# A change to a kernel

A Trainium2 kernel in Tile for eight cores. Each change is traced through the code before it is run; then its result is given, and at the end why.

## The inputs

From the reference program:

~~~python
kernel_name = 'mk_adj_resnorm_d2_adj_r2_b83687'
~~~

The reference program's inputs, by name, type and shape, before any split over the cores:

~~~text
x: bfloat16 [16, 512, 128]
adj: bfloat16 [16, 512, 512]
L0_gnn_w_se: bfloat16 [3, 128]
L0_gnn_b_se: bfloat16 [3]
L0_gnn_conv1_w: bfloat16 [128, 128, 1]
L0_gnn_bn1_g: bfloat16 [128]
L0_gnn_bn1_b: bfloat16 [128]
L0_gnn_bn1_m: bfloat16 [128]
L0_gnn_bn1_v: bfloat16 [128]
L0_gnn_conv2_w: bfloat16 [128, 128, 17]
L0_gnn_bn2_g: bfloat16 [128]
L0_gnn_bn2_b: bfloat16 [128]
L0_gnn_bn2_m: bfloat16 [128]
L0_gnn_bn2_v: bfloat16 [128]
L0_gnn_w_msg: bfloat16 [128, 128]
L0_gnn_b_msg: bfloat16 [128]
L0_gnn_w_ih: bfloat16 [384, 256]
L0_gnn_b_ih: bfloat16 [384]
L0_gnn_w_hh: bfloat16 [384, 128]
L0_gnn_b_hh: bfloat16 [384]
L1_gnn_W: bfloat16 [128, 128]
L1_gnn_bW: bfloat16 [128]
L1_gnn_wai: bfloat16 [1, 128]
L1_gnn_bai: bfloat16 [1]
L1_gnn_waj: bfloat16 [1, 128]
L1_gnn_baj: bfloat16 [1]
~~~

## The kernel

This version passes the check below. Parts that the changes do not touch are left out, as marked.

~~~python
import concourse.tile as tile
from concourse import bass, mybir
from concourse.libnrt import ArmIdentity, fabric_of
AF = mybir.ActivationFunctionType
OP = mybir.AluOpType
ET = mybir.EngineType
BF = mybir.dt.bfloat16
I16 = mybir.dt.int16
F32 = mybir.dt.float32
F32R = mybir.dt.float32r
ALL = ("core_a", "core_b", "hbm")
NB, N, D, TAPS, PAD = 2, 512, 128, 17, 8
MASK_NEG, SINK_NEG = -9000000000000000.0, -1000000000.0
def input_shard_spec():
    return {"x": (ALL, None, None), "adj": (ALL, None, None)}
class Bank:
    def __init__(self, shape, dt, name):
        self.shape, self.dt, self.name = shape, dt, name
        self.users, self.ap, self.spare = 0, None, 0
class Step:
    def __init__(self, ways, reads, writes, bias, lag):
        self.tilt, self.hold, self.pick = 0, 0, -1
        self.ways, self.reads, self.writes, self.bias, self.lag = ways, reads, writes, bias, lag
        self.eng, self.cost, self.fn = ways[0]
        self.deps, self.succ = {}, []
        self.banks = [k for k in reads if isinstance(k, Bank)]
class Plan:
    LAT = {("PE", "PE"): 0, ("V", "V"): 127, ("A", "A"): 142, ("G", "G"): 98, ("G", "V"): 80, ("V", "G"): 190, ("V", "A"): 128,
           ("A", "V"): 152, ("A", "G"): 70, ("V", "PE"): 150, ("A", "PE"): 155}
    def __init__(self):
        self.steps, self.seen_w, self.seen_r, self.bias = [], {}, {}, 0
    def add(self, ways, reads=(), writes=(), lag=0):
        s = Step(ways, list(reads), list(writes), self.bias, lag)
        for k in s.reads:
            for w in self.seen_w.get(k, ()):
                s.deps[w] = True
        for k in s.writes:
            for r in self.seen_r.get(k, ()):
                s.deps[r] = True
            if isinstance(k, Bank):
                for w in self.seen_w.get(k, ()):
                    s.deps[w] = True
        for k in s.reads:
            self.seen_r.setdefault(k, []).append(s)
        for k in s.writes:
            if isinstance(k, Bank):
                self.seen_w[k] = [s]
                self.seen_r[k] = []
            else:
                self.seen_w.setdefault(k, []).append(s)
        for k in set(s.reads + s.writes):
            if isinstance(k, Bank):
                k.users += 1
        s.deps.pop(s, None)
        self.steps.append(s)
        return s
    def lat(self, a, b):
        return a.lag + self.LAT.get((a, b), 200 if a == "PE" else 170 if b == "PE" else 140)
    def order(self, arrivals, engine_free):
# ... lines 60 to 62 left out
        for s in steps:
            for d in s.deps:
                d.succ.append(s)
        for s in reversed(steps):
            s.rank = s.cost + max([s.lag + self.LAT.get((s.eng, t.eng), 150) + t.rank for t in s.succ], default=0)
        for s in steps:
            s.prio = s.rank + s.bias + s.tilt
            s.at = {}
            s.base = max([arrivals[k] for k in s.reads if k in arrivals], default=0)
            s.left = len(s.deps)
        left = {}
        for s in steps:
# ... lines 75 to 80 left out
        while todo:
            best = None
            for s in todo:
                need = [k for k in s.writes if isinstance(k, Bank) and k not in where]
                t0 = 0
                if need:
                    ok = [b for b in banks if b is not None]
                    if len(ok) <= max(k.spare for k in need):
                        continue
                    t0 = min(ok)
# ... lines 91 to 104 left out
            for k in need:
                i = min((b, i) for i, b in enumerate(banks) if b is not None)[1]
                banks[i] = None
                where[k] = i
                got.append((k, i))
            cost = w[1]
            if w[0] == "PE":
                tick = int((t + 1906) // 3413)
                cost *= 1.0 if ticks.get(tick - 1, 0) > 1570 else 1.62
                ticks[tick] = ticks.get(tick, 0) + w[1]
            end = t + cost
            free_at[w[0]] = end
            for k in s.banks:
                if k not in reader or reader[k][1] < end:
                    reader[k] = (w[0], end)
            end_all = max(end_all, end)
            out.append((s, w, t, got))
            todo.remove(s)
            for u in s.succ:
                for x in u.ways:
                    u.at[x[0]] = max(u.at.get(x[0], 0), end + s.lag + self.LAT.get((w[0], x[0]), 200 if w[0] == "PE" else 170 if x[0] == "PE" else 140))
                u.left -= 1
                if not u.left:
                    todo.append(u)
            for k in set(s.reads + s.writes):
                if isinstance(k, Bank):
                    left[k] -= 1
                    if not left[k]:
                        banks[where[k]] = end + 190
        assert len(out) == len(steps), "unplaced steps"
        return end_all, out
    def emit(self, order, alloc):
        for s, w, t, got in order:
            for k, i in got:
                k.ap = alloc(k, i)
            w[2]()
GH = "nmpT{}"
YH = "n{}"
GATE = (0, 0)
ONE_S = (1, 1)
ADD_M = (1, 1)
HALF = (1, 1)
ON_PE = (0, 1)
BIAS_Z = (0, 1)
SPLIT_Y = (0, 0)
TILT = [-337581, -337276, -336942, -336727, -346323, 163507, 165270, -191582, -257468, 136563, -296200, -248383, -245364, 141762, 90701, -241780, 38065, -258928, -133567, -242518, 108645, -217129, -409568, -250980, 58225, -245752, 113279, -245461, -267462, -244611, 49675, 35879, 82890, -131455, 54009, -122335, 41415, -312615, -12620, 71016, -255029, -7385, -208715, -220903, -330220, -200974, -324340, 118919, -322824, 98004, 101321, -204847, -342796, -321209, -388820, -298309, -348964, -240482, 1137, -165731, 55694, -222337, 70068, -263341, -149955, -247092, -350144, -219097, -286912, -348598, -156011, -353443, -246340, -286864, -248594, 92687, 110288, 114419, 24794, 36759, 36121, -250639, -291370, 4951, -396174, -133609, -118934, 25007, 80048, -166633, -130087, -385232, 105487, 34565, -307254, -3224, -138243, -230135, -238904, -125142, -140343, -364674, -247501, 78861, -174979, -234347, -7104, -233959, -268867, 86607, 6037, -35964, 111504, -320193, 101803, -237908, -322375, -321188, -233282, 25948, -4790, 7897, -129155, -155250, -113172, -218293, 1007, -151578, 113228, -24418, 91976, 109164, -121392, -267954, -267861, 7951, -266638, -160198, -150256, -313358, -160707, 115690, 116311, -240619, 113100, -24189, -134347, -296541, -154427, -119314, -403098, -292644, -291718, 135697, 107610, 6701, -285652, -114389, -359536, -292346, -323602, -161115, 42550, -213493, -220815, 116460, -119964, -174549, -353001, 106135, 99407, 47435, -2601, 22293, -180610, 9264, 35418, 109222, 91256, 6083, -360386, 124035, 56318, -211065, -359396, -291769, -163238, -160319, -163556, 93106, -207149, -361000, 121803, -306569, -157577, 155491, 110207, -310877, -455826, -229779, -454314, -40823, -277231, -198046, -107232, -210029, -204986, -14091, 175036, 66216, -249579, 176804, -16591, -246356, -246263, -369913, -191536, -253796, -141183, -237832, -292406, -153021, -138872, -242131, 82424, -91243, -259872, 113873, -25609, 104224, -238037, -279833, -279504, -389927, -423053, -295559, -413638, -259025, 17864, -313073, -153969, -237794, -388188, 81620, -319626, -279599, -416412, -232215, -254749, -179205, 52501, -247412, -99443, -234779, 48109, -333440, 144323, -316018, 161049, -280979, -315691, -315110, -402522, -254946, -234101, -205105, -224581, -184668, 25036, -162662, -299574, -286818, -203899, 174010, 130104, -168778, 35080, 348, -324344, -328105, 2450, -92179, 35166, -109033, -321777, -135479, -140573, 166456, -432658, -255727, 137525, 89197, -252604, -210988, -231658, 60823, 56669, -295170, 121701, -96534, -102588, 2182, -4842, 112701, 138048, 73659, 26442, 126465, 127388, -256748, 101637, -275439, -141604, -154202, -153916, 40392, -149292, -158891, -4052, -251109, 15618, -309730, -252619, 3185, 11655, -376366, -2946, -159107, 13148, -306556, -267286, -158095, 127243, -144245, 110281, -290507, -6972, 110482, -250248, -374184, -203391, -248480, 106121, -199443, 100531, 24286, -63481, -364756, -298961, -63995, -274640, -256843, -136039, -119084, 22568, -11475, 108916, -236671, 11446, -167302, -111724, -419348, -421639, 12861, -253481, -165668, -157892, 101315, -11978, -262065, 67308, -239171, -253797, -11812, 77552, -220014, -247080, -325622, 6564, 48864, -246338, 19838, -96311, 83400, -296342, -237977, -231924, -429541, -236835, 14759, -419257, -171961, -212988, -108216, -83041, -169077, -173568, -177972, -238293, -225789, -262771, -266017, -300597, 140255, -195113, 155842, 46718, 50712, -311317, -162617, 47155, 146801, -326467, 30172, -397877, -391502, 31750, -260157, -151646, 52515, -241210, -321721, -277816, -249635, 47634, -273777, 28969, 37409, 44740, -279664, 99015, -275258, -146006, -300737, -243520, -396940, -345845, 134232, -270288, -240460, 78077, 48739, -200473, 135185, -379624, -267679, 44908, 208532, 50672, 45241, -256651, 54752, -344624, 38113, 49834, -250683, 102569, -268039, 6519, -168031, 104307, -19051, -310394, -148592, -127763, -311012]
HOLD = [-29, 197, -283, 0, 0, 376, 1166, 633, 0, 392, 546, 1250, 596, 69, 121, 243, 127, 0, 880, -780, 0, -336, 233, 0, 270, 227, 0, 0, 821, 313, 0, 0, 0, -61, 0, 0, 0, 576, 0, 0, 581, 433, 0, 173, 0, 0, 0, 461, 6, 308, 0, 0, 394, -247, 240, -97, 466, 0, -273, 0, 0, -67, 2251, -176, 486, 108, 50, 63, -185, 251, 301, 0, 456, 149, -143, 97, 594, 830, 0, 0, 0, 938, 0, 16, 78, 585, -182, 0, 479, 590, 0, 931, 514, 0, 591, -205, 94, -202, 0, 0, 87, 741, 933, 563, -38, -101, -197, -30, -263, -23, 23, 0, -100, -211, -1382, 0, 0, -72, -173, -85, -550, -75, 1618, 0, 0, 0, 43, 187, -52, 6, 44, 109, 0, -258, 174, 38, 32, 23, 177, -1500, 0, 0, -180, -83, -146, -154, 57, 0, -43, -238, 0, -644, -121, -84, 625, -1105, -1161, 65, 509, -393, 425, 265, 0, 254, 0, 0, -263, 0, 0, 231, 270, 0, 84, 357, 627, 318, 354, -1500, -1500, -1342, 851, -567, 141, -227, 342, -683, 0, 0, 404, 0, -71, 0, 52, 401, 208, 253, 203, 0, 427, 411, 442, 441, 880, 929, 1236, 266, 366, 518, 0, 1402, -1500, 18, 985, 528, 808, 547, 79, -1486, -177, -194, 0, -1158, 60, -522, -118, 376, -501, 0, -44, 135, 398, 489, 0, 457, 0, 0, 360, -125, -381, 1278, 0, -28, 265, 1198, 56, 423, 570, 0, 0, 0, 0, 286, -275, 441, 0, -18, 213, 0, 73, 0, 0, 0, -274, 1095, -344, -265, 380, 0, 339, 1366, 181, 451, 352, 300, -278, 944, 0, -546, 370, 969, -374, -564, 13, -207, -75, 508, 542, 547, 1707, 58, 0, 732, 933, -250, 381, -98, -198, -230, 47, 0, 30, 0, 0, 51, 320, -368, 376, 328, 0, 386, 0, 0, 347, 952, 901, 0, -338, 943, 869, 176, 0, 357, -322, 0, -272, 23, -342, -135, 718, 771, 401, 0, 0, 263, 486, 0, -217, 502, 1289, 1254, 0, 170, 387, 0, 0, 338, -399, -330, 169, 474, -556, 91, 281, 524, -164, 11, 476, 51, -394, 28, -254, 471, 608, -425, 219, -922, 19, 454, 262, 0, 0, -269, -320, 0, 587, 456, -1500, 0, 0, 876, 216, 46, -135, -303, 264, 0, -1500, -192, -271, 490, 321, -180, 415, -320, 253, 0, 0, 0, 0, 0, 0, 0, 498, 970, 898, -379, 510, 213, 556, 172, 463, 345, 0, 105, 378, 0, 833, -329, 0, 915, 133, -334, 0, 502, 7, 258, 0, 398, 127, -365, -1500, 0, 0, 0, 0, -183, -70, 1411, 1142, 364, 308, 0, 1, 727, 0, 397, 69, 330, 734, -380, 410, -1307, -1474, 49, -1092, 0, 98, 0, -20, 0, 0, 0, 1859, 1918, 1377, 1823]
PICK = [-1, -1, -1, -1, 0, 1, -1, -1, -1, 0, -1, -1, -1, -1, -1, 1, -1, -1, -1, -1, -1, -1, -1, -1, -1, -1, -1, -1, -1, -1, -1, 0, -1, 0, -1, 1, -1, -1, -1, -1, -1, -1, -1, -1, -1, -1, -1, -1, -1, 1, -1, 0, -1, -1, 1, -1, -1, -1, -1, -1, -1, -1, -1, -1, -1, 1, 1, -1, -1, 1, -1, -1, -1, -1, -1, -1, 0, -1, -1, -1, 0, -1, -1, -1, -1, -1, -1, -1, -1, -1, -1, -1, -1, -1, -1, -1, -1, -1, -1, -1, -1, 1, -1, -1, 0, -1, -1, -1, -1, -1, -1, -1, -1, -1, -1, -1, -1, -1, -1, -1, -1, -1, 0, -1, -1, 1, 1, -1, -1, -1, -1, -1, -1, -1, -1, -1, -1, -1, -1, -1, -1, -1, -1, -1, -1, -1, -1, -1, -1, 0, -1, -1, -1, -1, -1, -1, -1, -1, -1, -1, -1, 0, 1, -1, -1, -1, -1, -1, 1, -1, -1, -1, -1, -1, 0, -1, 1, -1, -1, -1, -1, -1, -1, -1, -1, -1, -1, -1, -1, -1, -1, -1, -1, -1, -1, -1, -1, -1, -1, -1, 1, -1, 0, -1, -1, 0, 0, -1, -1, 1, -1, -1, -1, -1, -1, -1, -1, 0, 1, -1, -1, 0, 1, -1, -1, -1, 0, -1, -1, 0, -1, -1, -1, -1, 0, -1, 0, -1, 1, 1, 0, -1, -1, -1, -1, -1, -1, -1, -1, -1, -1, 0, -1, -1, -1, -1, 0, -1, -1, -1, 1, -1, -1, -1, -1, -1, 1, -1, -1, -1, 1, -1, -1, -1, -1, -1, -1, -1, -1, -1, -1, -1, -1, -1, -1, -1, -1, -1, -1, -1, -1, -1, -1, -1, 0, -1, -1, -1, -1, -1, -1, -1, -1, -1, -1, -1, -1, -1, -1, -1, -1, -1, -1, -1, -1, 1, 1, 0, -1, -1, -1, -1, -1, -1, -1, -1, -1, -1, 1, -1, -1, -1, -1, -1, -1, -1, -1, -1, -1, 1, 0, -1, -1, -1, -1, -1, -1, -1, -1, -1, -1, 0, 0, -1, -1, -1, -1, -1, 1, -1, -1, -1, -1, -1, -1, -1, -1, -1, -1, -1, -1, -1, -1, -1, -1, -1, -1, 1, 1, -1, -1, -1, -1, -1, -1, -1, -1, -1, -1, -1, 1, -1, 1, 1, 1, 0, 1, -1, -1, 1, -1, -1, -1, -1, -1, 1, 0, -1, -1, -1, -1, -1, 2, -1, -1, -1, -1, -1, -1, 0, -1, -1, -1, -1, -1, -1, -1, 0, -1, 0, -1, 0, 0, -1, -1, -1, -1, -1, -1, -1, -1, -1, -1, -1, -1, -1, -1, -1, 0, -1, -1, -1, -1, -1, -1, 0, -1, 1, -1, -1, -1, -1, -1, -1, -1, -1]
GATHERS = [[(0, 4)], [(0, 2), (2, 4)]]
def kernel(tc, ins, outs):
    nc = tc.nc
    V, S, T, G = nc.vector, nc.scalar, nc.tensor, nc.gpsimd
    out = outs[0]
    PIECES = 3
    with tc.sbuf_pool(name="const", bufs=1) as cp, tc.psum_pool(name="banks", bufs=1) as pp:
        def const(shape, dt, name):
            return cp.tile(shape, dt, name=name)
        land = const([128, 8, NB, 512], BF, "land")
        with tc.collective(replica_groups=[list(range(8))], shared_outs=[land[:]], sems=PIECES) as cc, \
                tc.manual_schedule():
            body(tc, nc, V, S, T, G, ins, out, const, pp, land, cc)
def body(tc, nc, V, S, T, G, ins, out, const, pp, land, cc):
    idle = const([128, 512], BF, "idle")
    V.memset(idle[:], 0.0)
    ident = const([128, 128], BF, "ident")
    ones = const([128, 128], BF, "ones")
    V.memset(ones[:], 1.0)
    G.affine_select(out=ident[:], in_=ones[:], compare_op=OP.is_equal, fill=0.0, base=0,
                    pattern=[[-1, 128]], channel_multiplier=1)
    xN = const([128, NB, 4, D], BF, "xN")
    wse = const([3, D], BF, "wse")
    vB = const([4, D], BF, "vB")
    vD = const([4, D], BF, "vD")
    vC = const([9, D], BF, "vC")
    c1N = const([128, D], BF, "c1N")
    c2N = const([128, D * TAPS], BF, "c2N")
    adjN = const([128, NB, 4, N], BF, "adjN")
    wihN = const([128, 3, 2 * D], BF, "wihN")
    whhN = const([128, 3, D], BF, "whhN")
    wmN = const([128, D], BF, "wmN")
    WN = const([128, D], BF, "WN")
    bmrow = const([128, D], BF, "bmrow")
    bab = const([128, 2], BF, "bab")
    V.memset(bmrow[:], 0.0)
    V.memset(bab[:], 0.0)
    ld = nc.sync.dma_start
    bnv = ["bn1_v", "bn2_v", "bn1_g", "bn2_g", "bn1_m", "bn2_m", "bn1_b", "bn2_b"]
    def tokens(src):
        return src.rearrange("(h p k) d -> p h k d", h=2, k=2)
    def tiles(dst):
        return dst.rearrange("p (h k) d -> p h k d", h=2)
    def row(q, t, i, name):
        q(out=t[i:i + 1, :], in_=ins["L0_gnn_" + name][None, :])
    ld(out=tiles(xN[:, 0]), in_=tokens(ins["x"][0]))
    ld(out=wse[:], in_=ins["L0_gnn_w_se"][:, :])
    ld(out=tiles(xN[:, 1]), in_=tokens(ins["x"][1]))
# ... lines 201 to 230 left out
    R = [const([96, 512], F32R, f"R{b}") for b in range(NB)]
    L = [const([96, 512], F32R, f"L{b}") for b in range(NB)]
# ... lines 233 to 241 left out
    def dcost(n, x=1.0):
        return 65 + n / 0.96 / x
    def acost(n, aps=0, sb=0):
        return (93 if sb else 51) + 0.833 * n + 93 * aps
    def dve(n, fn, r, w, x=1.0):
        plan.add([("V", dcost(n, x), fn)], r, w)
    def act(n, fn, r, w, aps=0, sb=0):
        plan.add([("A", acost(n, aps, sb), fn)], r, w)
    def pool(cost, fn, r, w, lag=0):
        plan.add([("G", cost, fn)], r, w, lag)
    def pe(n, fn, r, w):
        plan.add([("PE", 0.514 * n, fn)], r, w)
    def evac(n, dst, src, r, w, x=1.0):
        plan.add([("V", dcost(n, x), lambda: V.tensor_copy(dst, src())), ("A", acost(n), lambda: S.copy(dst, src()))], r, w)
    def either(n, fn, r, w, x=1.0):
        plan.add([("V", dcost(n, x), lambda: fn(V)), ("G", (2.2 if x > 1 else 2.4) * n + 30, lambda: fn(G))], r, w)
    def mm(bank, sub, lhsT, rhs, start, stop, n, r):
        pe(n, lambda: T.matmul(sub(bank.ap), lhsT=lhsT, rhs=rhs, start=start, stop=stop, skip_group_check=True),
           r, [bank])
    def load_vc():
        for k, (dst, src) in enumerate(((vC[0:3, :], ins["L0_gnn_b_ih"].rearrange("(g p) -> g p", p=128)),
                                        (vC[3:6, :], ins["L0_gnn_b_hh"].rearrange("(g p) -> g p", p=128)),
                                        (vC[6:7, :], ins["L1_gnn_wai"][:, :]), (vC[7:8, :], ins["L1_gnn_waj"][:, :]),
                                        (vC[8:9, :], ins["L1_gnn_bW"][None, :]), (bab[0:1, 0:1], ins["L1_gnn_bai"][None, :]),
                                        (bab[0:1, 1:2], ins["L1_gnn_baj"][None, :]))):
            pool(500, lambda dst=dst, src=src: G.dma_start(out=dst, in_=src), [], ["vC" if k < 5 else "bab"], 2000)
    def stay_warm():
        for k in range(4):
            p = Bank([128, 512], F32, f"warm{k}")
            p.spare = 2
            mm(p, whole, idle[:, 0:128], idle[:], True, True, 512, ["warm"])
    def warm_up():
        p = Bank([128, 512], F32, "warmps")
        for k in range(4):
            mm(p, whole, idle[:, 0:128], idle[:], True, True, 512, [])
# ... lines 277 to 280 left out
    def tposes(bank, srcs, r, n=128, k=128):
        def go():
            for i, s in enumerate(srcs):
                T.transpose(bank.ap[:, i] if len(srcs) > 1 else bank.ap[:], s, ident[0:k, 0:k])
        pe(n * len(srcs), go, r, [bank])
    def x_front(b):
        p = Bank([128, 4, 128], BF, f"xTp{b}")
        tposes(p, [xN[:, b, j] for j in range(4)], [f"x{b}"])
        evac(512, xT[b][:], lambda: p.ap[:].rearrange("p j q -> p (j q)"), [p], [f"xT{b}"], 2)
    def wse_prep():
        p = Bank([128, 3], BF, "wsep")
        tposes(p, [wse[:]], ["wse"], 3, 3)
        dve(9, lambda: V.tensor_copy(Wrep[:].rearrange("c (k w) -> c k w", w=32)[:, :, 0:3],
                                     p.ap[:].unsqueeze(1).broadcast_to([128, 3, 3])), [p], ["Wrep"])
# ... lines 295 to 307 left out
    def wm_prep():
        p = Bank([128, 128], BF, "wmp")
        tposes(p, [wmN[:]], ["wm"])
        evac(128, wmT[:], lambda: p.ap[:], [p], ["wmT"], 2)
    bmb = const([128, 128], BF, "bmb")
    def bm_prep():
        p = Bank([128, 128], F32, "bmp")
        mm(p, whole, ones[:], bmrow[:], True, True, 128, ["bm"])
        evac(128, bmb[:], lambda: p.ap[:], [p], ["bmb"])
    def message(b):
        p = Bank([128, 4, 128], F32, f"msgp{b}")
        def go():
            if not ADD_M[b]:
                T.matmul(p.ap[:], lhsT=ones[:], rhs=bmrow[:].unsqueeze(1).broadcast_to([128, 4, 128]),
                         start=True, stop=False, skip_group_check=True)
            for j in range(4):
                T.matmul(p.ap[:, j], lhsT=xT[b][:, 128 * j:128 * j + 128], rhs=wmT[:], start=(ADD_M[b] and j == 0),
                         stop=(j == 3), skip_group_check=True)
# ... lines 326 to 343 left out
                def go(i=i, pa=pa, h=h):
                    for j in range(4):
                        T.transpose(pa.ap[:, i, j], adjN[:, b, j].rearrange("p (h q k) -> p h k q", h=2, k=2)[:, h, i],
                                    ident[:])
# ... lines 348 to 390 left out
            def go(p=pw, k0=k0, kn=kn):
                for k in range(kn):
                    T.matmul(p.ap[:, k], lhsT=c2v[:, k0 + k], rhs=dg2[:], start=(k == 0), stop=True,
                             skip_group_check=True)
# ... lines 395 to 400 left out
    PARTS = [[(0, 256), (256, 512)] if HALF[b] else [(0, 512)] for b in range(NB)]
    def conv(b):
# ... lines 403 to 417 left out
        ue, to = [const([128, 256], F32, f"{nm}{b}") for nm in ("ue", "to")]
# ... lines 419 to 426 left out
        either(256, lambda o: o.tensor_tensor(hp(ve[:]), xk[:, 0], hp(ue[:]), OP.add), [f"ue{b}", f"xT{b}"], [f"ve{b}"])
        every = [f"xcT{b}{t}" for t in range(len(PARTS[b]))]
        plan.add([("V", dcost(256, 4) + 63, lambda: V.tensor_scalar(ck[:, 0], hp(ve[:]), bi[:, 1:2], 0.0, OP.add, OP.max)),
                  ("A", acost(256, 1, 1), lambda: S.activation(ck[:, 0], hp(ve[:]), AF.Relu, bias=bi[:, 1:2]))],
                 [f"ve{b}", "bi"], every)
        for t, (lo, hi) in enumerate(PARTS[b]):
            conv_part(b, t, lo // 2, hi // 2, mix, t2, vo, ck)
    def conv_part(b, t, lo, hi, mix, t2, vo, ck):
        n = hi - lo
        q = Bank([128, n], F32, f"cs{b}{t}")
        for a in range(9):
            lhsT, key = (wsum[:, a], "wsum") if a < 8 else (w2T[:, 16], "w2T4")
            mm(q, whole, lhsT, mix[:, a + lo:a + hi], a == 0, a == 8, n, [key, f"mix{b}"])
        dve(n + 64, lambda: V.scalar_tensor_tensor(vo[:, lo:hi], q.ap[:], bi[:, 1:2], t2[:, lo:hi], OP.add, OP.add),
            [q, "bi", f"t2{b}"], [f"vo{b}{t}"])
        dst = ck[:, 1, lo // 128:hi // 128]
        src = vo[:, lo:hi].rearrange("d (h p) -> d h p", p=128)
        plan.add([("V", dcost(n, 4), lambda: V.tensor_scalar(dst, src, 0.0, None, OP.max)),
                  ("A", acost(n, 0, 1), lambda: S.activation(dst, src, AF.Relu))], [f"vo{b}{t}"], [f"xcT{b}{t}"])
    wihT = const([128, 2, 3, 128], BF, "wihT")
    whhT = const([128, 3, 128], BF, "whhT")
    WT = const([128, 128], BF, "WT")
# ... lines 449 to 491 left out
        def go():
            T.matmul(p3.ap[:, 0:128], lhsT=bWrep[:], rhs=cen[:], start=True, stop=True, skip_group_check=True)
            T.matmul(p3.ap[:, 128:130], lhsT=bWrep[:], rhs=cb[:, 6:8], start=False, stop=False, skip_group_check=True)
            T.matmul(p3.ap[:, 128:130], lhsT=ones[:], rhs=bab[:], start=False, stop=True, skip_group_check=True)
# ... lines 496 to 502 left out
    SQ = float(D) ** 0.5
    def gru(b):
        tiles_ = [const([128, 512], BF, f"{nm}{b}") for nm in ("tr", "tz", "q", "zm", "w", "n", "e", "wq", "x3")]
        x3 = tiles_[-1]
        plan.add([("V", dcost(512, 4), lambda: V.tensor_scalar(x3[:], xT[b][:], 3.0, None, OP.mult)),
                  ("G", 1452, lambda: G.tensor_scalar(x3[:], xT[b][:], 3.0, None, OP.mult))], [f"xT{b}"], [f"x3{b}"])
        for t, (lo, hi) in enumerate(PARTS[b]):
            gru_part(b, t, lo, hi, *tiles_)
    def gru_part(b, u, lo, hi, tr, tz, q, zm, w, n, e, w0, x3):
        c, N_, B = slice(lo, hi), hi - lo, f"{b}{u}"
        for dst, name, g in ((tr, "r", 0), (tz, "z", 1)):
            p = Bank([128, N_], F32, f"{name}{B}")
# ... lines 515 to 529 left out
            def wpool():
                G.tensor_tensor(w0[:, c], tz[:, c], xT[b][:, c], OP.mult)
                G.tensor_tensor(w[:, c], w0[:, c], x3[:, c], OP.add)
# ... lines 533 to 548 left out
        for h in range(lo // 256, hi // 256):
            K = f"{b}{h}"
            py = Bank([128, 2, 129], F32, f"y{K}")
            for k, (src, key, wt) in enumerate(terms):
                def go(src=src, wt=wt, k=k, py=py, h=h):
                    for i in range(2):
                        c0 = 256 * h + 128 * i
                        T.matmul(py.ap[:, i, 0:128], lhsT=src[:, c0:c0 + 128], rhs=wt[:], start=(i == 0 and k == 0),
                                 stop=(k == len(terms) - 1), skip_group_check=True)
                    if not k:
                        T.matmul(py.ap[:, :, 128], lhsT=ones[:], rhs=root[:], start=False, stop=True,
                                 skip_group_check=True)
                pe(256 if k else 300, go, [key, "cen", "cenm", YH.format(B)] if k < len(terms) - 1 else [key], [py])
            ss, r = [const([128, 2], F32, f"{nm}{K}") for nm in ("ss", "rb")]
            for i in range(2):
# ... lines 564 to 567 left out
            def onact(h=h, r=r, py=py):
                for i in range(2):
                    S.activation(x1[b][:, 2 * h + i], py.ap[:, i, 0:128], AF.Copy, scale=r[:, i:i + 1])
# ... lines 571 to 577 left out
    negm = [const([128, 4, N], BF, f"negm{b}") for b in range(NB)]
    yo = [land[:, 0, b].rearrange("p (j d) -> p j d", j=4) for b in range(NB)]
    def mask(b):
        for j in range(4):
            plan.add([("G", 1880, lambda j=j: G.tensor_scalar(negm[b][:, j], adjN[:, b, j], 0.0, MASK_NEG, OP.is_le, OP.mult)),
                      ("V", dcost(512, 4), lambda j=j: V.tensor_scalar(negm[b][:, j], adjN[:, b, j], 0.0, MASK_NEG,
                                                                       OP.is_le, OP.mult))], [f"adj{b}"], [f"ng{b}{j}"])
    def attn(b):
        vjx, vix, cx, kj, ki, kc = vj8, vi8, C8, "vj8", "vi8", "C8"
        X1T = [f"x1T{b}0", f"x1T{b}1"]
        def natural(sub, lhsT, r, start, stop):
            for h in range(2):
                mm(sub, lambda ap, h=h: ap[:, 256 * h:256 * h + 256], lhsT,
                   x1T[b][:, 256 * h:256 * h + 256].rearrange("d (k p) -> d p k", k=2), start and not h, stop, 256,
                   r + ([f"x1T{b}{h}"] if start else X1T))
# ... lines 593 to 602 left out
        def go():
            for j in range(4):
                T.matmul(pai.ap[:, j:j + 1], lhsT=x1T[b][:, 128 * j:128 * j + 128], rhs=vix[:], start=(j == 0),
                         stop=(j == 3), skip_group_check=True)
# ... lines 607 to 611 left out
            def goz(pz=pz, h=h):
                for j in range(2):
                    c0 = 256 * h + 128 * j
                    T.matmul(pz.ap[:, j], lhsT=x1T[b][:, c0:c0 + 128], rhs=WT[:], start=(j == 0),
                             stop=(j == 1), skip_group_check=True)
                if BIAS_Z[b]:
                    T.matmul(pz.ap[:], lhsT=share[:], rhs=bWb[:].unsqueeze(1).broadcast_to([128, 2, 128]), start=False,
                             stop=True, skip_group_check=True)
# ... lines 620 to 626 left out
        for h in range(2):
            K = f"{b}{h}"
# ... lines 629 to 658 left out
                def gop(pr=sk[:, i, 0:512], pt=pt, i=i):
                    for jm in range(4):
                        T.transpose(pt.ap[:, i, jm], pr.rearrange("p (h q k) -> p h k q", h=2, k=2)[:, jm // 2, jm % 2], ident[:])
# ... lines 662 to 664 left out
                def gov(pT=pT, po=po, i=i):
                    for jm in range(4):
                        T.matmul(po.ap[:, i], lhsT=pT[:, jm], rhs=zS[b][:, jm], start=(i == 0 and jm == 0),
                                 stop=(jm == 3), skip_group_check=True)
                pe(516, gov, [f"pT{K}{i}", f"zS{b}"], [po])
            dve(8, lambda den=den, po=po, sk=sk: V.tensor_tensor(den[:], po.ap[:, :, 128], sk[:, :, 512], OP.add),
                [po, f"pr{K}0", f"pr{K}1"], [f"den{K}"])
            dve(8, lambda den=den, y=y: V.tensor_scalar(y[:, :, 128], den[:], (1e-5 * D) ** 0.5, None, OP.mult),
                [f"den{K}"], [f"dd{K}"])
            if SPLIT_Y[b]:
                dx = const([128, 2, 128], F32, f"dx{K}")
                either(256, lambda o, dx=dx, den=den, h=h: o.tensor_tensor(
                    dx[:], x1[b][:, 2 * h:2 * h + 2], den[:].unsqueeze(2).broadcast_to([128, 2, 128]), OP.mult),
                    [f"den{K}", f"x1{K}"], [f"dx{K}"])
                dve(256, lambda y=y, dx=dx, po=po: V.tensor_tensor(y[:, :, 0:128], po.ap[:, :, 0:128], dx[:], OP.add),
                    [po, f"dx{K}"], [f"y2{K}0", f"y2{K}1"])
            for i in range(2):
                j = 2 * h + i
                if not SPLIT_Y[b]:
                    dve(190, lambda y=y, i=i, j=j, po=po, den=den: V.scalar_tensor_tensor(
                        y[:, i, 0:128], x1[b][:, j], den[:, i:i + 1], po.ap[:, i, 0:128], OP.mult, OP.add),
                        [po, f"den{K}", f"x1{K}"], [f"y2{K}{i}"])
                junk = const([128, 129], F32, f"junkb{K}{i}")
                plan.add([("A", acost(129, 1, 1), lambda y=y, i=i, ss=ss, junk=junk: S.activation(
                               junk[:], y[:, i], AF.Square, scale=1 / SQ, accum_out=ss[:, i:i + 1])),
                          ("V", dcost(137), lambda y=y, i=i, ss=ss, junk=junk: V.tensor_tensor_reduce(
                               junk[:], y[:, i], y[:, i], scale=1.0 / D, scalar=0.0, op0=OP.mult, op1=OP.add,
                               accum_out=ss[:, i:i + 1]))], [f"y2{K}{i}", f"dd{K}"], [f"ss2{K}"])
            pool(664, lambda ss=ss, rb=rb: G.tensor_tensor(rb[:], ss[:], nhalf[:, 0:2], OP.pow), [f"ss2{K}"], [f"rrb{K}"])
            def yact(y=y, rb=rb, h=h):
                for i in range(2):
                    S.activation(yo[b][:, 2 * h + i], y[:, i, 0:128], AF.Copy, scale=rb[:, i:i + 1])
            plan.add([(e, c, lambda y=y, rb=rb, h=h, o=o: o.tensor_tensor(
                yo[b][:, 2 * h:2 * h + 2], y[:, :, 0:128], rb[:].unsqueeze(2).broadcast_to([128, 2, 128]), OP.mult))
                for e, c, o in (("V", 337, V), ("G", 570, G))] + [("A", 2 * acost(128, 1, 1), yact)],
                [f"rrb{K}", f"y2{K}0", f"y2{K}1"], [f"yo{K}"])
        for n, (lo, hi) in enumerate(GATHERS[b]):
            pool(400, lambda n=n, lo=lo, hi=hi: gather(b, lo, hi, n + sum(len(g) for g in GATHERS[:b])),
                 [f"yo{b}{h}" for h in range(2) if lo <= 2 * h < hi], [f"sent{b}{n}"], 2500)
            plan.add([("Q", 637 * (hi - lo), lambda: None)], [f"sent{b}{n}"], [f"stored{b}{n}"])
    def gather(b, lo, hi, piece):
        src = yo[b][:, lo:hi].rearrange("p j d -> p (j d)")
        lnd = land[:, :, b, D * lo:D * hi]
        dst = out.rearrange("(r b) (h p k) d -> b h p r (k d)", b=NB, h=2, k=2)[b]
        fab = fabric_of("TRN2")
        everyone = [ArmIdentity(k, n=128) for k in range(128)]
        by_logical = {a.logical: a for a in everyone}
        sem = cc.sems[piece]
        for arm in tc.SwitchCoreId(engines=[ET.Pool, ET.SP], n=128):
            rank = arm.logical % 8
            base = arm.logical - rank
            r0 = by_logical[base].pa
            mask = lambda a: fab.get_dma_mask(a.pa.rid, int(a.pa.se_id), r0.rid, int(r0.se_id))
            if rank:
                cc.remote_dma(lnd[:, rank], src, remote_sem=sem, pid=r0.pnc,
                              routing_id=r0.rid, dma_engine_mask=mask(arm))
            else:
                inc = sum(bin(mask(by_logical[base + r])).count("1") for r in range(1, 8))
                for h in range(lo // 2, hi // 2):
                    nc.sync.dma_start(out=dst[h][:, 0], in_=land[:, 0, b, 256 * h:256 * h + 256])
                cc.wait_entry_barrier(synchronizes=[])
                cc.wait_inc(sem, inc, acquire=[lnd[:, 1:]])
                for h in range(lo // 2, hi // 2):
                    nc.sync.dma_start(out=dst[h][:, 1:], in_=land[:, 1:, b, 256 * h:256 * h + 256])
    warm_up()
    plan.bias = -20000
    plan.add([("V", 541, lambda: V.memset(R[1][32:64].bitcast(F32), -1.0)),
              ("G", 600, lambda: G.memset(R[1][32:64].bitcast(F32), -1.0))], [], ["RL1"])
    plan.add([("V", 541, lambda: V.memset(L[1][0:32].bitcast(F32), -1.0)),
              ("G", 600, lambda: G.memset(L[1][0:32].bitcast(F32), -1.0))], [], ["RL1"])
    for o, src, x, op, r, w in ((cen, ident, -1.0 / 128, OP.add, [], "cen"), (cenm, cen, -1.0, OP.mult, ["cen"], "cenm")):
        plan.add([("V", 103, lambda o=o, src=src, x=x, op=op: V.tensor_scalar(o[:], src[:], x, None, op)),
                  ("G", 420, lambda o=o, src=src, x=x, op=op: G.tensor_scalar(o[:], src[:], x, None, op))], r, [w])
    plan.bias = 30000
    for b in range(NB):
        x_front(b)
    wse_prep()
    wm_prep()
    if any(ADD_M):
        bm_prep()
    conv_prep()
    load_vc()
    gate_prep()
    attn_prep()
    for b in range(NB):
        plan.bias = 30000 * (1 - b)
        sim(b)
        message(b)
        nmp(b)
        conv(b)
        gru(b)
        plan.bias = 0 * (1 - b)
        mask(b)
        attn(b)
    plan.bias = -90000
    stay_warm()
    arrivals = dict(x0=2400, wse=2400, x1=3150, adj0=4750, vB=4780, c1=4980, c2=6750, wm=6950, bm=6950, wih=7550, whh=8100, adj1=9650, W=9850, warm=2400, vD=6800, vC=9900)
    engine_free = dict(V=2050, A=1500, G=4150, PE=550, Q=0)
    for s, t, h, k in zip(plan.steps, TILT, HOLD, PICK):
        s.tilt, s.hold, s.pick = t, h, k
    plan.arrv, plan.efv = arrivals, engine_free
    best = plan.order(arrivals, engine_free)
    plan.emit(best[1], lambda k, i: pp.tile(k.shape, k.dt, name=k.name, tag=f"bank{i}"))
    return best
~~~

## The check

Each version is built for the chip and then run in the instruction-level simulator with its race detector on. The run must end, and the outputs must be finite and agree with the reference within bounds. A version can fail by a data race, a semaphore race, a deadlock, NaN or inf, wrong values, a read of memory that it has not written, or a refusal by the build. The simulator fills memory that was never written with NaN and refuses most reads of bytes that still belong to an earlier tile. Tile gives a tile its slot at its first write; tiles of one tag take their slots in the order in which the code first writes them, while other ready work may be reordered; a deadlock over slots is found when the kernel is built.

## Change 1, to the kernel above

~~~diff
--- before.py
+++ after.py
@@ -147,20 +147,20 @@
 ON_PE = (0, 1)
 BIAS_Z = (0, 1)
 SPLIT_Y = (0, 0)
-TILT = [-337581, -337276, -336942, -336727, -346323, 163507, 165270, -191582, -257468, 136563, -296200, -248383, -245364, 141762, 90701, -241780, 38065, -258928, -133567, -242518, 108645, -217129, -409568, -250980, 58225, -245752, 113279, -245461, -267462, -244611, 49675, 35879, 82890, -131455, 54009, -122335, 41415, -312615, -12620, 71016, -255029, -7385, -208715, -220903, -330220, -200974, -324340, 118919, -322824, 98004, 101321, -204847, -342796, -321209, -388820, -298309, -348964, -240482, 1137, -165731, 55694, -222337, 70068, -263341, -149955, -247092, -350144, -219097, -286912, -348598, -156011, -353443, -246340, -286864, -248594, 92687, 110288, 114419, 24794, 36759, 36121, -250639, -291370, 4951, -396174, -133609, -118934, 25007, 80048, -166633, -130087, -385232, 105487, 34565, -307254, -3224, -138243, -230135, -238904, -125142, -140343, -364674, -247501, 78861, -174979, -234347, -7104, -233959, -268867, 86607, 6037, -35964, 111504, -320193, 101803, -237908, -322375, -321188, -233282, 25948, -4790, 7897, -129155, -155250, -113172, -218293, 1007, -151578, 113228, -24418, 91976, 109164, -121392, -267954, -267861, 7951, -266638, -160198, -150256, -313358, -160707, 115690, 116311, -240619, 113100, -24189, -134347, -296541, -154427, -119314, -403098, -292644, -291718, 135697, 107610, 6701, -285652, -114389, -359536, -292346, -323602, -161115, 42550, -213493, -220815, 116460, -119964, -174549, -353001, 106135, 99407, 47435, -2601, 22293, -180610, 9264, 35418, 109222, 91256, 6083, -360386, 124035, 56318, -211065, -359396, -291769, -163238, -160319, -163556, 93106, -207149, -361000, 121803, -306569, -157577, 155491, 110207, -310877, -455826, -229779, -454314, -40823, -277231, -198046, -107232, -210029, -204986, -14091, 175036, 66216, -249579, 176804, -16591, -246356, -246263, -369913, -191536, -253796, -141183, -237832, -292406, -153021, -138872, -242131, 82424, -91243, -259872, 113873, -25609, 104224, -238037, -279833, -279504, -389927, -423053, -295559, -413638, -259025, 17864, -313073, -153969, -237794, -388188, 81620, -319626, -279599, -416412, -232215, -254749, -179205, 52501, -247412, -99443, -234779, 48109, -333440, 144323, -316018, 161049, -280979, -315691, -315110, -402522, -254946, -234101, -205105, -224581, -184668, 25036, -162662, -299574, -286818, -203899, 174010, 130104, -168778, 35080, 348, -324344, -328105, 2450, -92179, 35166, -109033, -321777, -135479, -140573, 166456, -432658, -255727, 137525, 89197, -252604, -210988, -231658, 60823, 56669, -295170, 121701, -96534, -102588, 2182, -4842, 112701, 138048, 73659, 26442, 126465, 127388, -256748, 101637, -275439, -141604, -154202, -153916, 40392, -149292, -158891, -4052, -251109, 15618, -309730, -252619, 3185, 11655, -376366, -2946, -159107, 13148, -306556, -267286, -158095, 127243, -144245, 110281, -290507, -6972, 110482, -250248, -374184, -203391, -248480, 106121, -199443, 100531, 24286, -63481, -364756, -298961, -63995, -274640, -256843, -136039, -119084, 22568, -11475, 108916, -236671, 11446, -167302, -111724, -419348, -421639, 12861, -253481, -165668, -157892, 101315, -11978, -262065, 67308, -239171, -253797, -11812, 77552, -220014, -247080, -325622, 6564, 48864, -246338, 19838, -96311, 83400, -296342, -237977, -231924, -429541, -236835, 14759, -419257, -171961, -212988, -108216, -83041, -169077, -173568, -177972, -238293, -225789, -262771, -266017, -300597, 140255, -195113, 155842, 46718, 50712, -311317, -162617, 47155, 146801, -326467, 30172, -397877, -391502, 31750, -260157, -151646, 52515, -241210, -321721, -277816, -249635, 47634, -273777, 28969, 37409, 44740, -279664, 99015, -275258, -146006, -300737, -243520, -396940, -345845, 134232, -270288, -240460, 78077, 48739, -200473, 135185, -379624, -267679, 44908, 208532, 50672, 45241, -256651, 54752, -344624, 38113, 49834, -250683, 102569, -268039, 6519, -168031, 104307, -19051, -310394, -148592, -127763, -311012]
-HOLD = [-29, 197, -283, 0, 0, 376, 1166, 633, 0, 392, 546, 1250, 596, 69, 121, 243, 127, 0, 880, -780, 0, -336, 233, 0, 270, 227, 0, 0, 821, 313, 0, 0, 0, -61, 0, 0, 0, 576, 0, 0, 581, 433, 0, 173, 0, 0, 0, 461, 6, 308, 0, 0, 394, -247, 240, -97, 466, 0, -273, 0, 0, -67, 2251, -176, 486, 108, 50, 63, -185, 251, 301, 0, 456, 149, -143, 97, 594, 830, 0, 0, 0, 938, 0, 16, 78, 585, -182, 0, 479, 590, 0, 931, 514, 0, 591, -205, 94, -202, 0, 0, 87, 741, 933, 563, -38, -101, -197, -30, -263, -23, 23, 0, -100, -211, -1382, 0, 0, -72, -173, -85, -550, -75, 1618, 0, 0, 0, 43, 187, -52, 6, 44, 109, 0, -258, 174, 38, 32, 23, 177, -1500, 0, 0, -180, -83, -146, -154, 57, 0, -43, -238, 0, -644, -121, -84, 625, -1105, -1161, 65, 509, -393, 425, 265, 0, 254, 0, 0, -263, 0, 0, 231, 270, 0, 84, 357, 627, 318, 354, -1500, -1500, -1342, 851, -567, 141, -227, 342, -683, 0, 0, 404, 0, -71, 0, 52, 401, 208, 253, 203, 0, 427, 411, 442, 441, 880, 929, 1236, 266, 366, 518, 0, 1402, -1500, 18, 985, 528, 808, 547, 79, -1486, -177, -194, 0, -1158, 60, -522, -118, 376, -501, 0, -44, 135, 398, 489, 0, 457, 0, 0, 360, -125, -381, 1278, 0, -28, 265, 1198, 56, 423, 570, 0, 0, 0, 0, 286, -275, 441, 0, -18, 213, 0, 73, 0, 0, 0, -274, 1095, -344, -265, 380, 0, 339, 1366, 181, 451, 352, 300, -278, 944, 0, -546, 370, 969, -374, -564, 13, -207, -75, 508, 542, 547, 1707, 58, 0, 732, 933, -250, 381, -98, -198, -230, 47, 0, 30, 0, 0, 51, 320, -368, 376, 328, 0, 386, 0, 0, 347, 952, 901, 0, -338, 943, 869, 176, 0, 357, -322, 0, -272, 23, -342, -135, 718, 771, 401, 0, 0, 263, 486, 0, -217, 502, 1289, 1254, 0, 170, 387, 0, 0, 338, -399, -330, 169, 474, -556, 91, 281, 524, -164, 11, 476, 51, -394, 28, -254, 471, 608, -425, 219, -922, 19, 454, 262, 0, 0, -269, -320, 0, 587, 456, -1500, 0, 0, 876, 216, 46, -135, -303, 264, 0, -1500, -192, -271, 490, 321, -180, 415, -320, 253, 0, 0, 0, 0, 0, 0, 0, 498, 970, 898, -379, 510, 213, 556, 172, 463, 345, 0, 105, 378, 0, 833, -329, 0, 915, 133, -334, 0, 502, 7, 258, 0, 398, 127, -365, -1500, 0, 0, 0, 0, -183, -70, 1411, 1142, 364, 308, 0, 1, 727, 0, 397, 69, 330, 734, -380, 410, -1307, -1474, 49, -1092, 0, 98, 0, -20, 0, 0, 0, 1859, 1918, 1377, 1823]
-PICK = [-1, -1, -1, -1, 0, 1, -1, -1, -1, 0, -1, -1, -1, -1, -1, 1, -1, -1, -1, -1, -1, -1, -1, -1, -1, -1, -1, -1, -1, -1, -1, 0, -1, 0, -1, 1, -1, -1, -1, -1, -1, -1, -1, -1, -1, -1, -1, -1, -1, 1, -1, 0, -1, -1, 1, -1, -1, -1, -1, -1, -1, -1, -1, -1, -1, 1, 1, -1, -1, 1, -1, -1, -1, -1, -1, -1, 0, -1, -1, -1, 0, -1, -1, -1, -1, -1, -1, -1, -1, -1, -1, -1, -1, -1, -1, -1, -1, -1, -1, -1, -1, 1, -1, -1, 0, -1, -1, -1, -1, -1, -1, -1, -1, -1, -1, -1, -1, -1, -1, -1, -1, -1, 0, -1, -1, 1, 1, -1, -1, -1, -1, -1, -1, -1, -1, -1, -1, -1, -1, -1, -1, -1, -1, -1, -1, -1, -1, -1, -1, 0, -1, -1, -1, -1, -1, -1, -1, -1, -1, -1, -1, 0, 1, -1, -1, -1, -1, -1, 1, -1, -1, -1, -1, -1, 0, -1, 1, -1, -1, -1, -1, -1, -1, -1, -1, -1, -1, -1, -1, -1, -1, -1, -1, -1, -1, -1, -1, -1, -1, -1, 1, -1, 0, -1, -1, 0, 0, -1, -1, 1, -1, -1, -1, -1, -1, -1, -1, 0, 1, -1, -1, 0, 1, -1, -1, -1, 0, -1, -1, 0, -1, -1, -1, -1, 0, -1, 0, -1, 1, 1, 0, -1, -1, -1, -1, -1, -1, -1, -1, -1, -1, 0, -1, -1, -1, -1, 0, -1, -1, -1, 1, -1, -1, -1, -1, -1, 1, -1, -1, -1, 1, -1, -1, -1, -1, -1, -1, -1, -1, -1, -1, -1, -1, -1, -1, -1, -1, -1, -1, -1, -1, -1, -1, -1, 0, -1, -1, -1, -1, -1, -1, -1, -1, -1, -1, -1, -1, -1, -1, -1, -1, -1, -1, -1, -1, 1, 1, 0, -1, -1, -1, -1, -1, -1, -1, -1, -1, -1, 1, -1, -1, -1, -1, -1, -1, -1, -1, -1, -1, 1, 0, -1, -1, -1, -1, -1, -1, -1, -1, -1, -1, 0, 0, -1, -1, -1, -1, -1, 1, -1, -1, -1, -1, -1, -1, -1, -1, -1, -1, -1, -1, -1, -1, -1, -1, -1, -1, 1, 1, -1, -1, -1, -1, -1, -1, -1, -1, -1, -1, -1, 1, -1, 1, 1, 1, 0, 1, -1, -1, 1, -1, -1, -1, -1, -1, 1, 0, -1, -1, -1, -1, -1, 2, -1, -1, -1, -1, -1, -1, 0, -1, -1, -1, -1, -1, -1, -1, 0, -1, 0, -1, 0, 0, -1, -1, -1, -1, -1, -1, -1, -1, -1, -1, -1, -1, -1, -1, -1, 0, -1, -1, -1, -1, -1, -1, 0, -1, 1, -1, -1, -1, -1, -1, -1, -1, -1]
-GATHERS = [[(0, 4)], [(0, 2), (2, 4)]]
+TILT = [238251, 238579, 767972, 661070, 694934, 553851, 612187, 608256, 193334, 557079, 190911, 224678, 88343, 557315, 703310, 217568, 693206, 635018, 846810, 575004, 556629, 634520, 680816, 580270, 705788, 571911, 579500, 746376, 676322, 551605, 694467, 216830, 688925, 558888, 690686, 200571, 696912, 230332, 691797, 146487, 683791, 488872, 734687, 736636, 660981, 636988, 642881, 495502, 693794, 178717, 694596, 87169, 41002, 690964, 476520, 690127, 251251, 217652, 514125, 483839, 460871, 580867, 79450, 735684, 203327, 264469, 253815, 81115, 756018, 655943, 205543, 213202, 495093, 868693, 222599, 344470, 614635, 206153, 695008, 577040, 69717, 722822, 704397, 702143, 73139, 698415, 679674, 684537, 222219, 581178, 824383, 685071, 864542, 695547, 219984, 56885, 681448, 692701, 238896, 85982, 635703, 586513, 702955, 65038, 729345, 692215, 681114, 687151, 688764, 691635, 683424, 845562, 675293, 689544, 696040, 688220, 686516, 851032, 693290, 692540, 683521, 846266, 69795, 257051, 195732, 487961, 635885, 532780, 684161, 677537, 842967, 647030, 677541, 649443, 677891, 689617, 636249, 573274, 478303, 681927, 249302, 681921, 680856, 647317, 649525, 852811, 650698, 640245, 95138, 194097, 554649, 690340, 650403, 170930, 640785, 735082, 638266, 634577, 641869, 651017, 259233, 561693, 586190, 633883, 658052, 691871, 165476, 648049, 186372, 175681, 607240, 731242, 638746, 104396, 548446, 73208, 72440, 690969, 651839, 626487, 659368, 247957, 731546, 168400, 717960, 728602, 578516, 579632, 190554, 168311, 850567, 168651, 629242, 725389, 580396, 753028, 640028, 644604, 644662, 103770, 62610, 199369, 645732, 584281, 86818, 778480, 249709, 194843, 473299, 90939, 97799, 51727, 229578, 156059, 736920, 644241, 104195, 263239, 597032, 107732, 235216, 697468, 599696, 734642, 250799, 400842, 494124, 76682, 489686, 750025, 195783, 465679, 154141, 463449, 78593, 152743, 78464, 540845, 107037, 98199, 98177, 74684, 249755, 73375, 354210, 73795, 698447, 160766, 79772, 484724, 217481, 744896, 402962, 214457, 492948, 112425, 501529, 444592, 240522, 541029, 107030, 103447, 390211, 0, 0, 736320, 690191, 264870, 611134, 243113, 556624, 224948, 226097, 486381, 97631, 192055, 674418, 625750, 107564, 759654, 283705, 91133, 225570, 714316, 720044, 718106, 731452, 293591, 623933, 190330, 662958, 221791, 481278, 689861, 874648, 130260, 518755, 719102, 874185, 777787, 719399, 666440, 761185, 758765, 142884, 639609, 489633, 487070, 317474, 212065, 827264, 316810, 50681, 98868, 90490, 360913, 233849, 476818, 137574, 91258, 645285, 51867, 825441, 641906, 218603, 668382, 202531, 51419, 319733, 92922, 69412, 477178, 625594, 358357, 37227, 61134, 121630, 625954, 456459, 213797, 69108, 69577, 596342, 122299, 397390, 720236, 692254, 215347, 175646, 389074, 692995, 358192, 192480, 60055, 586351, 335725, 622289, 624675, 205919, 693538, 96005, 837698, 67907, 243848, 262194, 819618, 236237, 255134, 252513, 154175, 461579, 732884, 692177, 366259, 218037, 362416, 693260, 786600, 775418, 777936, 591378, 733835, 622429, 99097, 644115, 229829, 198452, 135187, 477856, 697615, 238764, 819761, 148944, 211996, 196616, 78059, 616919, 136180, 603138, 538953, 783212, 475263, 862853, 730242, 666746, 246306, 417294, 71686, 482635, 764397, 759400, 463415, 621674, 69827, 88971, 203974, 863104, 697460, 621056, 460298, 546635, 251115, 124100, 570644, 478561, 156658, 202511, 717318, 718444, 66827, 76183, 700998, 542515, 701491, 96512, 470783, 193620, 74862, 463469, 244113, 69587, 720084, 646307, 860379, 621000, 249554, 420926, 485764, 162563, 216289, 625650, 125882, 626632, 106093, 103537, 73820, 626050, 196825, 542524, 543227, 84731, 388863, 543740, 391720, 636762, 614379, 448931, 784556]
+HOLD = [0, 199, -37, 0, -339, 610, 0, -22, -340, 552, 0, 93, 6, -374, 0, 172, 0, 0, 274, -327, 0, -243, 44, -358, 0, 0, -207, 84, 0, 4, 0, -346, -8, 0, 30, -343, 79, 427, 142, 87, -87, 254, 327, 413, 352, 0, 0, 0, -60, 0, 149, 0, 0, 173, 46, -6, 0, 0, -350, -84, 0, 511, -1500, -1500, -20, 96, -185, 461, 22, 0, 194, -93, 0, 0, -51, 0, 455, -52, 71, -40, 0, 562, 273, -11, 325, 371, 327, 0, 0, 0, 42, 78, 521, 77, 402, 0, -176, 160, -349, 95, 104, 409, 401, -1500, 504, 29, 687, 84, 0, 0, 142, 0, -71, 164, 0, 0, 0, -355, -29, 100, 0, -150, -292, 0, 0, 211, 0, 0, -246, -250, -453, -97, -51, 0, 98, -43, 0, 0, 0, -820, -323, -457, 91, -239, 0, 71, 0, -323, 0, -57, -57, -1500, -178, 0, 815, -1452, -889, -588, 0, -1500, 0, 193, 0, -1401, -266, -422, -257, 0, -366, 269, 53, 0, 0, -190, 0, -18, 502, -1500, -430, -250, 187, -1500, -89, -158, 355, -1500, 288, -300, -77, -1500, -327, -54, -548, 81, 0, 0, 53, -446, -227, 0, -109, -3, 223, 0, 467, 186, 0, -305, 0, 1267, -19, 235, 1120, -175, 337, 0, 354, 1212, 399, 185, -257, 64, -284, 0, -36, 366, 207, 0, 0, 484, 356, 152, -379, 75, 989, -189, 107, 380, -240, 0, 0, -43, 582, 192, 70, -282, 253, -225, -135, 372, 299, 417, 0, 0, 216, 0, 324, 103, 390, -47, 0, 0, 0, 0, 0, 0, 287, 0, 0, 57, 360, -237, 0, 381, -2, -248, 269, 1125, 201, -331, 562, 1168, 0, 13, 186, -1158, -281, -126, 351, -175, 0, 0, -242, 1133, 385, 432, 65, 209, -311, 0, -232, 74, 369, -102, 357, 304, 377, 253, 0, 0, -34, 243, 0, -475, -243, 0, 0, -250, 0, 864, 462, -164, 0, 380, 15, 0, -68, 0, -286, 1369, 1011, 558, 330, -273, 0, -133, 0, 171, 0, -161, 0, -112, 422, -259, 0, -262, 213, 0, 0, 0, -273, -373, 0, 0, 171, 0, 526, 353, 204, -57, 133, 427, 0, -118, -514, 357, 0, -310, 281, 0, -176, -224, -223, 200, -241, 0, -79, -12, -23, 334, 0, 475, 0, 0, -140, -715, 0, 38, 59, -97, 437, -832, 0, 0, 0, 0, 0, -30, 7, 168, -71, 113, -4, -34, 536, 711, 583, -990, 59, 279, 216, 2, 534, 350, 0, 0, 330, 571, 592, 552, 490, 0, 0, 0, 140, 0, 135, -62, 0, 594, 202, 59, 0, -295, 0, 0, -393, -289, -77, 1070, 1467, 193, 0, 0, -387, 475, 297, 454, 448, 514, 156, 0, 0, -431, -288, 85, -656, -289, 598, 228, 0, 435, 97, 0, 244, 805, 582, 596]
+PICK = [-1, -1, -1, -1, 1, 1, -1, 0, -1, -1, -1, 1, -1, -1, -1, 1, -1, 0, -1, -1, -1, -1, -1, -1, -1, -1, -1, -1, -1, 0, -1, 1, -1, 0, -1, 1, -1, 0, -1, 1, -1, -1, -1, -1, -1, -1, -1, -1, -1, 0, -1, -1, -1, -1, 1, -1, -1, -1, -1, -1, -1, -1, 0, -1, -1, 0, -1, -1, -1, 1, -1, -1, -1, -1, -1, -1, -1, 1, -1, -1, 1, -1, -1, -1, -1, -1, -1, -1, -1, -1, -1, -1, -1, -1, -1, -1, -1, -1, -1, -1, -1, 1, -1, -1, 1, -1, -1, -1, -1, -1, -1, -1, -1, -1, -1, -1, -1, -1, -1, -1, -1, -1, -1, -1, -1, 1, -1, -1, -1, -1, -1, -1, -1, -1, -1, -1, -1, -1, -1, -1, -1, -1, -1, -1, -1, -1, -1, -1, -1, 0, 0, -1, -1, -1, -1, -1, -1, -1, -1, -1, -1, -1, -1, -1, -1, -1, -1, -1, 0, -1, -1, -1, -1, -1, 0, -1, 1, -1, -1, -1, -1, -1, -1, -1, -1, -1, -1, 0, 0, -1, -1, -1, -1, -1, -1, -1, -1, -1, -1, -1, 0, -1, -1, -1, 1, 0, 1, -1, -1, -1, 0, -1, -1, -1, -1, -1, -1, -1, 1, -1, -1, 1, 1, -1, -1, -1, 0, -1, -1, 1, -1, -1, -1, -1, -1, -1, 0, -1, 1, -1, 0, -1, -1, 0, -1, -1, -1, -1, -1, -1, -1, 0, -1, -1, -1, -1, -1, -1, 0, -1, 1, -1, -1, -1, -1, -1, -1, -1, -1, -1, -1, -1, 1, -1, -1, -1, -1, -1, -1, -1, -1, -1, -1, -1, -1, -1, -1, -1, -1, -1, -1, -1, -1, 1, -1, -1, 1, -1, -1, -1, -1, -1, -1, -1, -1, -1, -1, -1, -1, -1, -1, -1, -1, -1, 1, -1, -1, 1, 1, 0, -1, -1, -1, -1, -1, -1, -1, -1, -1, -1, -1, -1, -1, -1, -1, -1, -1, -1, -1, -1, -1, 0, -1, -1, -1, -1, -1, -1, -1, -1, -1, -1, -1, 0, 1, -1, -1, -1, -1, -1, -1, -1, -1, -1, -1, -1, 1, -1, 1, -1, -1, -1, -1, -1, -1, -1, -1, -1, -1, -1, 1, -1, -1, -1, -1, -1, -1, -1, -1, -1, -1, -1, 0, -1, -1, 1, -1, 0, -1, -1, -1, 1, -1, -1, -1, -1, -1, 1, 0, -1, -1, -1, -1, -1, 2, -1, -1, -1, -1, -1, -1, 0, -1, -1, -1, -1, -1, -1, -1, 1, -1, 1, -1, -1, -1, -1, -1, -1, -1, -1, -1, -1, -1, -1, -1, -1, -1, 0, -1, -1, -1, -1, -1, -1, -1, 0, -1, 1, -1, 1, -1, -1, -1, -1, -1, -1, -1, -1]
+GATHERS = [[(0, 2), (2, 4)], [(0, 2), (2, 4)]]
 def kernel(tc, ins, outs):
     nc = tc.nc
     V, S, T, G = nc.vector, nc.scalar, nc.tensor, nc.gpsimd
     out = outs[0]
-    PIECES = 3
+    PIECES = 4
     with tc.sbuf_pool(name="const", bufs=1) as cp, tc.psum_pool(name="banks", bufs=1) as pp:
         def const(shape, dt, name):
             return cp.tile(shape, dt, name=name)
         land = const([128, 8, NB, 512], BF, "land")
-        with tc.collective(replica_groups=[list(range(8))], shared_outs=[land[:]], sems=PIECES) as cc, \
+        with tc.collective(replica_groups=[list(range(8))], shared_outs=[land[:]], sems=2 * PIECES) as cc, \
                 tc.manual_schedule():
             body(tc, nc, V, S, T, G, ins, out, const, pp, land, cc)
 def body(tc, nc, V, S, T, G, ins, out, const, pp, land, cc):
@@ -700,8 +700,9 @@
                 [f"rrb{K}", f"y2{K}0", f"y2{K}1"], [f"yo{K}"])
         for n, (lo, hi) in enumerate(GATHERS[b]):
             pool(400, lambda n=n, lo=lo, hi=hi: gather(b, lo, hi, n + sum(len(g) for g in GATHERS[:b])),
-                 [f"yo{b}{h}" for h in range(2) if lo <= 2 * h < hi], [f"sent{b}{n}"], 2500)
+                 [f"yo{b}{h}" for h in range(2) if lo <= 2 * h < hi], [f"sent{b}{n}"], 2600)
             plan.add([("Q", 637 * (hi - lo), lambda: None)], [f"sent{b}{n}"], [f"stored{b}{n}"])
+    sent = {}
     def gather(b, lo, hi, piece):
         src = yo[b][:, lo:hi].rearrange("p j d -> p (j d)")
         lnd = land[:, :, b, D * lo:D * hi]
@@ -716,8 +717,12 @@
             r0 = by_logical[base].pa
             mask = lambda a: fab.get_dma_mask(a.pa.rid, int(a.pa.se_id), r0.rid, int(r0.se_id))
             if rank:
-                cc.remote_dma(lnd[:, rank], src, remote_sem=sem, pid=r0.pnc,
+                cc.remote_dma(lnd[:, rank], src, remote_sem=sem, local_sem=cc.sems[4 + piece], pid=r0.pnc,
                               routing_id=r0.rid, dma_engine_mask=mask(arm))
+                sent.setdefault(arm.logical, []).append((cc.sems[4 + piece], bin(mask(arm)).count("1"), src))
+                if len(sent[arm.logical]) == 4:
+                    for done, n, read in sent[arm.logical]:
+                        cc.wait_inc(done, n, acquire_for_writing=[read], block_collective=True)
             else:
                 inc = sum(bin(mask(by_logical[base + r])).count("1") for r in range(1, 8))
                 for h in range(lo // 2, hi // 2):
~~~

### Trace

1. The diff, in order.
 - `TILT`, `HOLD`, `PICK`: new per-step numbers, zipped onto `plan.steps`. They alter emission order, engine choice and bank indices (tags `bank{i}`).
 - `GATHERS`: batch 0 goes from one piece `(0, 4)` to `(0, 2), (2, 4)`.
 - `PIECES` 3 to 4, and `sems=PIECES` to `sems=2 * PIECES`, so 8 semaphores.
 - The gather step's lag goes from 2500 to 2600.
 - `sent = {}` is a new Python dict in `body`.
 - `cc.remote_dma` gains `local_sem=cc.sems[4 + piece]`; each sender records (semaphore, count, source). At its fourth record it issues `cc.wait_inc(done, n, acquire_for_writing=[read], block_collective=True)` for all four.

2. Piece numbers. `n + sum(len(g) for g in GATHERS[:b])` gives b=0: 0 and 1; b=1: 2+0=2 and 2+1=3. Remote semaphores are `cc.sems[0..3]`, local ones `cc.sems[4..7]`. The highest index is 7 of 8 and no index serves two purposes. Each remote semaphore collects one piece only, as the remote wait needs.

3. Shapes of the split piece on batch 0. For (0, 2): `src = yo[0][:, 0:2]` is [128, 256]; `lnd = land[:, :, 0, 0:256]`, so `lnd[:, rank]` is [128, 256]. For (2, 4): `land[:, :, 0, 256:512]`, again 256 wide. The store loop `range(lo // 2, hi // 2)` is h=0, then h=1, each reading `256 * h:256 * h + 256`. The two pieces cover 512 columns once each, and `dst[h]` is written once per h. No gap or overlap appears.

4. Is every byte of a piece written before it is sent? The step reads `[f"yo{b}{h}" for h in range(2) if lo <= 2 * h < hi]`: for (0, 2) that is `yo00`, for (2, 4) `yo01`. The writer of `yo{K}` fills `yo[b][:, 2 * h:2 * h + 2]` by either of its three ways. Thus h=0 fills j=0,1, exactly the columns of (0, 2). The narrower key matches the narrower source.

5. Receiver side. `inc` sums the mask bit counts for r=1..7 on `sem`, and the remote DMAs of this piece come from those same seven ranks with `mask(arm)`. Each piece has its own semaphore, so increments of one piece cannot satisfy another's wait. `acquire=[lnd[:, 1:]]` names that piece's columns, which are what the store `land[:, 1:, b, 256 * h:256 * h + 256]` reads. `cc.wait_entry_barrier` now runs four times on rank 0 instead of three. The Trainium skill does not say how this call behaves; the old kernel already repeated it, and nothing in the hunk alters its arguments.

6. Can the new sender wait be unsatisfied? Each wait expects `bin(mask(arm)).count("1")` on the local semaphore. The remote side counts the same number per sender in `inc`, so one increment per engine in the mask is the convention already used. The Trainium skill says a DMA's participating engines each finish independently and post their own increments, which agrees with a count by engine. The source-side convention of `local_sem` is not printed; the count is consistent with the printed one.

7. Is the fourth record always reached, and by whom? `sent` is keyed by `arm.logical`, and every one of the 128 arms is traversed in each `gather` call. There are four calls, in any emission order, so each sender's list has lengths 1, 2, 3, 4, and the wait block is traced once, in the last call, for that arm. The tuples hold `done`, `n`, `read` by value, so loop variables do not go stale. The wait follows this arm's own four `remote_dma` calls. Those need `yo` data and nothing that follows the wait on the same core.

8. Could that wait close a cycle across cores? A sender waits for its own transfers into rank 0's `land`. Rank 0's entry barrier and wait stand in its own arm, and rank 0 waits for the senders' data; the senders have issued all their data before waiting. In its own arm rank 0 does nothing that a sender's completion needs. No cycle is seen.

9. Does rank 0 leave local semaphores touched? Rank 0 issues no `remote_dma`, so `cc.sems[4..7]` receive nothing on it. On a sender, each receives one transfer and meets one wait. No different increments can meet one wait.

10. Reordering by the new numbers. `order` appends a step to `todo` only when `u.left` reaches 0, so every output is a topological order of `deps`. Do undeclared reads depend on the old order? Printed sites: the squares read `y[:, i]` with `y2{K}{i}` and `dd{K}`, covering column 128; `den` reads `sk[:, :, 512]` under `pr{K}0` and `pr{K}1`; `onact` lies partly in lines left out. The `R[1]` and `L[1]` memsets write `RL1`, added before `sim`, so a reader with that key collects both. `ones`, `idle`, `bmrow` and `bab` are initialised before the plan. Parts of `sim`, `nmp`, `attn`, `gru_part` and `conv` are left out, and no guess is made.

11. Banks and accumulation. A bank key adds dependencies on earlier writers and readers (`isinstance(k, Bank)`), so the matmuls of one group keep their sequence: for `py`, k=0 with `start` precedes the later terms. The Trainium skill's PSUM page says `first_mm` clears bits over the whole bank; each `Bank` gets its own tile in `bank{i}`, and `banks[i]` is None until `left[k]` is 0. A slot is therefore re-taken only after the last user has been emitted. New bank numbers cannot make a tile's first write precede its predecessor's last read in emission order, so no slot cycle follows.

12. `PICK` values. The only 2 can suit only a three-way step, such as the `yo` scaling; the lists' alignment with the steps runs through lines left out. `zip` stops at the shortest list, and `Step` defaults `tilt, hold, pick = 0, 0, -1`, so a length difference raises nothing. Alternatives on Pool printed here (among them `either`, `x3`, `mask`, `yo`) touch SBUF tiles only, so a changed choice puts no PSUM operand on Pool.

13. Weighing. The split pieces, semaphore indices and counts agree. The riskiest new access is the sender's wait on `cc.sems[4 + piece]`, closed by the matching record `bin(mask(arm)).count("1")` and by issuing it after all four sends; the builder's treatment of `block_collective` stays unseen. The forecast is that the version passes, with a hang at that wait as the leading alternative.

Verdict before the run: it passes the check (chance of passing: 80 in 100).

### Result

The version passed the check.

## Why change 1 passed

A near version failed with a semaphore race:

~~~text
concourse.bass_interp.WorkerRaceCondition: Worker process crashed during simulation: 3 (exit code 1), 5 (exit code 1)
Worker 3 raised bass_rust.SemaphoreRace: Pool (I-4935) clears semaphore 105:collective_4_88 from 16 to 0 but is not ordered after these increments of it, which may then land after it:
Pool (I-1226) (incremented it to 16)
(The other workers' errors are in this exception's `raised`, and on stderr.)
~~~

From that version to this one:

~~~diff
--- before.py
+++ after.py
@@ -720,7 +720,7 @@
                 cc.remote_dma(lnd[:, rank], src, remote_sem=sem, local_sem=cc.sems[4 + piece], pid=r0.pnc,
                               routing_id=r0.rid, dma_engine_mask=mask(arm))
-                sent.setdefault(rank, []).append((cc.sems[4 + piece], bin(mask(arm)).count("1"), src))
-                if len(sent[rank]) == 4:
-                    for done, n, read in sent[rank]:
+                sent.setdefault(arm.logical, []).append((cc.sems[4 + piece], bin(mask(arm)).count("1"), src))
+                if len(sent[arm.logical]) == 4:
+                    for done, n, read in sent[arm.logical]:
                         cc.wait_inc(done, n, acquire_for_writing=[read], block_collective=True)
             else:
~~~

The riskiest place is the sender's new local semaphore. `cc.remote_dma` now also raises `cc.sems[4 + piece]` on the sending core, and that count has to be waited for before the semaphore is cleared. The rule comes from the message: a clear must be ordered after every earlier increment of that semaphore.

The line that keeps it is `sent.setdefault(arm.logical, [])`, with the test on `len(sent[arm.logical]) == 4`. Each `gather` call traces each arm once, and there are four calls. Every sender's arm therefore reaches its fourth record in the last call and announces four counts on four semaphores. With `block_collective=True` these run as Pool waits, after that arm's own four sends.

The near version keyed the list by `rank = arm.logical % 8`. Sixteen of the 128 arms share each rank, so the fourth append falls inside the first `gather` call, in the fourth arm traced for that rank. That one arm gets four waits, all on the same piece's semaphore. The length then runs to 64 and never equals 4 again, so the other fifteen arms get none.

Worker 3's run shows the result: Pool I-1226 raised semaphore 105 to 16, and Pool I-4935 cleared it with nothing ordering the two. I-1226 is likely the arm's `remote_dma`; the message names no source line. No chip run was made.

The trace in hindsight. The forecast was right. Step 7 decided it: `sent` is keyed by `arm.logical`, so each list has "lengths 1, 2, 3, 4" and every sender waits. That is the line the near version lacked.

Step 9 is false where it says rank 0's `cc.sems[4..7]` "receive nothing on it": no transfer lands there, but the join of the arms pads the others up to the largest announced total. The trace never considered the clear of the semaphores, which is what the near version's message concerns.

The pass settles for the simulator the doubts of steps 6, 8 and 13 about the `local_sem` count and a hang at the wait. Steps 10 and 12 rested partly on left-out lines of `order` and of the step builders.

To carry over. When a change gives each sender a local completion semaphore and collects the waits in a build-time dict filled across core arms, count the appends per key and check that every sending arm announces each count it raises before the semaphore is cleared.
